# A change to a kernel

A Trainium2 kernel in raw Bass. Each change is traced through the code before it is run; then its result is given, and at the end why.

## The inputs

From the reference program:

~~~python
kernel_name = 'mk_recurrent_d1_jaxref_r4_dee1c3'
_drawn_inputs = setup_inputs
def setup_inputs(seed: int=0):
    np.random.seed(seed)
    _w = jnp.asarray
    def _L0_attn_setup():
        import jax, jax.numpy as jnp
        import numpy as np
        B, S, H = (4, 512, 512)
        key = jax.random.key(seed)
        k1, k2, k3 = jax.random.split(key, 3)
        xav_qkv = float(np.sqrt(6.0 / (H + 3 * H)))
        xav_out = float(np.sqrt(6.0 / (H + H)))
        return {'hidden_states': jax.random.normal(k1, (B, S, H), dtype=jnp.float32), 'w_qkv': jax.random.uniform(k2, (3 * H, H), minval=-xav_qkv, maxval=xav_qkv, dtype=jnp.float32), 'b_qkv': jnp.zeros((3 * H,), dtype=jnp.float32), 'w_out': jax.random.uniform(k3, (H, H), minval=-xav_out, maxval=xav_out, dtype=jnp.float32), 'b_out': jnp.zeros((H,), dtype=jnp.float32)}
    _L0_attn_in = _L0_attn_setup()
    def _L0_ffn_setup():
        import jax, jax.numpy as jnp
        import numpy as np
        TOP_K = 2
        EPS = 1e-06
        key = jax.random.key(seed)
        ks = jax.random.split(key, 5)
        B, S, D, E = (4, 512, 512, 8)
        sd = 1.0 / np.sqrt(D)
        return {'x': jax.random.normal(ks[0], (B, S, D), jnp.float32), 'router_w': jax.random.normal(ks[1], (D, E), jnp.float32) * sd, 'router_b': jnp.zeros((E,), jnp.float32), 'expert_w': jax.random.normal(ks[2], (E, D, D), jnp.float32) * sd, 'expert_b': jnp.zeros((E, D), jnp.float32), 'proj_w': jax.random.normal(ks[3], (D, D), jnp.float32) * sd, 'proj_b': jnp.zeros((D,), jnp.float32), 'norm_w': jnp.ones((D,), jnp.float32)}
    _L0_ffn_in = _L0_ffn_setup()
    _d = {'L0_attn_hidden_states': _L0_attn_in['hidden_states'], 'L0_attn_w_qkv': _L0_attn_in['w_qkv'], 'L0_attn_b_qkv': _L0_attn_in['b_qkv'], 'L0_attn_w_out': _L0_attn_in['w_out'], 'L0_attn_b_out': _L0_attn_in['b_out'], 'L0_ffn_router_w': _L0_ffn_in['router_w'], 'L0_ffn_router_b': _L0_ffn_in['router_b'], 'L0_ffn_expert_w': _L0_ffn_in['expert_w'], 'L0_ffn_expert_b': _L0_ffn_in['expert_b'], 'L0_ffn_proj_w': _L0_ffn_in['proj_w'], 'L0_ffn_proj_b': _L0_ffn_in['proj_b'], 'L0_ffn_norm_w': _L0_ffn_in['norm_w']}
    _x0 = _d['L0_attn_hidden_states']
    _d['L0_attn_hidden_states'] = jax.random.normal(jax.random.fold_in(jax.random.key(seed), 1), (2, 1024, 512), dtype=_x0.dtype)
    del _x0
    return _d
def setup_inputs(seed=0):
    import zlib
    import numpy as np
    out = dict(_drawn_inputs(seed))
    spreads = {'L0_attn_b_qkv': (0.0, 0.1),
     'L0_attn_b_out': (0.0, 0.1),
     'L0_ffn_router_b': (0.0, 0.446),
     'L0_ffn_expert_b': (0.0, 0.8),
     'L0_ffn_proj_b': (0.0, 0.387),
     'L0_ffn_norm_w': (1.0, 0.2)}
    factors = {}
    for name, (base, spread) in spreads.items():
        noise = np.random.default_rng([zlib.crc32(name.encode()), seed]).standard_normal(out[name].shape)
        drawn = base * np.exp(spread * noise) if base else spread * noise
        out[name] = jnp.asarray(drawn.astype(out[name].dtype))
    for name, factor in factors.items():
        out[name] = (out[name] * factor).astype(out[name].dtype)
    return out
~~~

## The kernel

This version passes the check below. Parts that the changes do not touch are left out, as marked.

~~~python
from contextlib import ExitStack
import concourse.bass as bass
from concourse import mybir
P = 128
F32 = mybir.dt.float32
F32R = mybir.dt.float32r
I32 = mybir.dt.int32
ALU = mybir.AluOpType
ACT = mybir.ActivationFunctionType
AX = mybir.AxisListType
ds = bass.ds
LN_EPS = 1e-5
# ... lines 13 to 16 left out
        self.eng, self.sem, self.base, self.k, self.total = eng, sem, 0, 0, 0
# ... lines 18 to 21 left out
    def enter(self, turn, steps):
        self.total = self.base + self.k
        self.base, self.k, self.steps = self.total + turn * steps, 0, steps
    def leave(self, turns):
        assert self.k == self.steps, (self.k, self.steps)
        self.base, self.k = self.total + turns * self.steps, 0
def gated_attention_moe(nc, x, w_qkv, b_qkv, w_out_t, b_out, router_w, router_b,
                        expert_w, expert_b, proj_w, proj_b, norm_w, out):
    B, S, D = x.shape
    E = router_w.shape[1]
    T = B * S
    KC = D // P
    G = T // P
    GB = S // P
    QB = 4
# ... lines 37 to 45 stand in the diff
    x_v = x.rearrange("b (t p) h -> b p t h", p=P)
    x_g = x.rearrange("b (t p) h -> (b t) p h", p=P)
# ... lines 48 to 62 stand in the diff
    U = {}
    for k in ([("v", 0, t) for t in range(GB)]
              + [u for i in range(NB) for u in [("t", 0, i, n) for n in range(KC)]
# ... lines 66 to 72 left out
        U[k] = len(U)
# ... lines 74 to 77 left out
    with ExitStack() as ctx:
        def sb(name, shape, dt=F32, stack=ctx):
            return stack.enter_context(nc.sbuf_tensor(name, shape, dt))
        def sem(name):
            return ctx.enter_context(nc.semaphore(name))
        def sems(name, n):
            return [sem(f"{name}{i}") for i in range(n)]
        def bank(k):
            return ab[:, U[k] % 2, :]
        ident = sb("ident", [P, P])
        ones = sb("ones", [P, P])
        tri = sb("tri", [P, P])
# ... lines 90 to 100 stand in the diff
        stats = sb("stats", [P, G, 6])
# ... lines 102 to 106 left out
        rw = sb("rw", [P, KC, NP])
# ... lines 108 to 110 left out
        w1 = sb("w1", [P, G])
# ... lines 112 to 120 stand in the diff
        st_h = sb("st_h", [P, 2, KC, P], F32R)
        st_l = sb("st_l", [P, 2, KC, P], F32R)
        with ExitStack() as a:
            nw1 = sb("nw1", [P, 2, KC, D], F32R, a)
        xb = sb("xb", [P, GB, D])
        wraw = xb[:, :, :].rearrange("p (a c) n -> p a c n", a=2)
        gate1 = xb
        nw1_rows = nw1[:, :, :, :].rearrange("p a c n -> p (a c) n").bitcast(F32)
        xn = sb("xn", [P, 2, D])
# ... lines 130 to 146 left out
        with ExitStack() as a:
            raw = [sb(f"raw_{n}", [P, KC, D], F32, a) for n in ("q", "k", "v", "o")]
        with ExitStack() as a:
            bt_h = sb("bt_h", [P, KC, QB * P], F32R, a)
# ... lines 151 to 160 stand in the diff
            pw_h = sb("pw_h", [P, KC, D], F32R, a)
# ... lines 162 to 175 left out
            yy0 = sb("yy0", [P, 4, D], F32, a)
# ... lines 177 to 190 left out
        rows = (xn[:, 0, :], xn[:, 1, :], xg[:, 0, :], xg[:, 1, :])
# ... lines 192 to 195 left out
        wq_h, wq_l = t_h, t_l
        wk_h, wk_l = (v[:, :, :, :].rearrange("p a c n -> p (a c n)").rearrange("p (c n) -> p c n", c=KC)
                      for v in (pt_h, pt_l))
        bias_rows = prob[0:2, 0:2 * D]
# ... lines 200 to 205 left out
        sc = ctx.enter_context(nc.psum_tensor("sc", [P, 2, 2, 512], F32))
        tp = ctx.enter_context(nc.psum_tensor("tp", [P, 2, KC, P], F32))
        ab = ctx.enter_context(nc.psum_tensor("ab", [P, 2, D], F32))
# ... lines 209 to 211 left out
        rw_in = sem("rw_in")
# ... lines 213 to 217 left out
        const = sem("const")
# ... lines 219 to 231 left out
        xn_st = sems("xn_st", 4)
        t_done = sem("t_done")
# ... lines 234 to 239 left out
        ab_full = sem("ab_full")
# ... lines 241 to 245 left out
        ptr_done = sem("ptr_done")
        pt_hi = sem("pt_hi")
        pt_lo = sem("pt_lo")
        so_st = sems("so_st", 2)
# ... lines 250 to 252 left out
        gate_d = sem("gate_d")
# ... lines 254 to 264 stand in the diff
        e_lo = sem("e_lo")
        w_hi = sem("w_hi")
# ... lines 267 to 273 stand in the diff
        silu_d = sem("silu_d")
        y_st = sems("y_st", 2)
# ... lines 276 to 278 left out
        r0_in = sems("r0_in", 4)
        r1_in = sems("r1_in", 2)
# ... lines 281 to 301 left out
        o0_st = sems("o0_st", 4)
        o1_st = sems("o1_st", 2)
# ... lines 304 to 320 stand in the diff
            high, low = (W[:, e, 0, c, :], W[:, e, 1, c, :]) if e < E else (pw_h[:, c, :], pw_l[:, c, :])
            return k, wraw[:, k % 2, c, :], high, low
# ... lines 323 to 371 left out
        def _(sp):
            sp.sem_inc(so_st[0], 16)
            sp.sem_inc(so_st[1], 16)
            for c in range(KC):
                sp.dma_start(raw[2][:, c, :], wqkv_v[2][:, c, :]).then_inc(vo_in[c], 16)
                sp.dma_start(raw[3][:, c, :], wout_v[:, c, :]).then_inc(vo_in[c], 16)
                w = slice(2 * c, 2 * c + 2)
                sp.dma_start(xb[:, w, :], x_v[0][:, w, :]).then_inc(x_in[c], 16)
            for n in (0, 1):
# ... lines 381 to 392 stand in the diff
                    for k in range(E):
# ... lines 394 to 432 stand in the diff
                sp.dma_start(x0[:, p % 2, :], x_g[p]).then_inc(x0_in[p % 2], 16)
            def load_x1(j):
# ... lines 435 to 461 stand in the diff
                load_s(p)
                load_x0(p)
            sp.wait_ge(g_t, ROWS)
# ... lines 465 to 490 left out
        def _(pool):
# ... lines 492 to 497 left out
            pool.affine_select(out=tri[:, :], in_=ones[:, :], compare_op=ALU.is_gt, fill=0.0,
                               base=0, pattern=[[1, P]], channel_multiplier=-1).then_inc(const, 1)
            pool.iota(rank8[:, :, :], [[0, G], [-1, E]], base=E, channel_multiplier=0,
                      allow_small_or_imprecise_dtypes=True).then_inc(const, 1)
            pool.iota(thr[:, :, :], [[0, E], [P, G]], base=0, channel_multiplier=0,
# ... lines 503 to 517 stand in the diff
            for h in range(2):
                w = slice(h * GB // 2, (h + 1) * GB // 2)
                pool.dma_start(xb1[:, w, :], x_v[1][:, w, :]).then_inc(x1_in[h], 16)
            for m in range(4):
# ... lines 522 to 524 left out
                pool.tensor_tensor(low[:, c, :], raw[m // 2][:, c, :], high[:, c, :], ALU.subtract).then_inc(qk_split, 1)
            pool.wait_ge(st1_done, 1)
            batch_stats(pool, link, 1)
# ... lines 528 to 571 stand in the diff
                    for pos, y in ((pos1, y1), (pos2, y2)):
                        pool.indirect_dma_start(y[:, q, :], None, y_d,
                                                bass.IndirectOffsetOnAxis(pos[:, GB * s + p:GB * s + p + 1], 0))\
# ... lines 575 to 638 left out
        def _(act):
# ... lines 640 to 701 left out
            nc.scalar.copy(lt[0], sc[0:2 * NP, 0, :, :].rearrange("p a n -> p (a n)")).then_inc(lt_out, 1)
            t_hi(0, 0, 0)
            act.wait_ge(rt_done, 3)
# ... lines 705 to 712 stand in the diff
                    act.wait_ge(mw_st, 16)
                act.wait_ge(*raw_in(k))
                nc.scalar.copy(W[:, e, 0, :, :], wraw[:, k % 2, :, :]).then_inc(e_hi, 1)
            def attention_block(i):
# ... lines 717 to 719 left out
                def pt_split(j):
                    act.wait_ge(ptr_done, 1 + QB * i + j + 1)
                    nc.scalar.copy(pt_h[:, j % 2, :, :], tp[:, :, :, :].rearrange("p a c n -> p (a c) n"))\
                        .then_inc(pt_hi, 1)
# ... lines 724 to 731 stand in the diff
# ... lines 732 to 736 left out
# ... lines 737 to 744 stand in the diff
                nc.scalar.activation(yt[:, h, :], yt[:, h, :], ACT.Silu).then_inc(silu_d, 1)
            def w_high(m):
                k, whole, high, _ = halves(m)
                act.wait_ge(*raw_in(k))
                nc.scalar.copy(high, whole).then_inc(w_hi, 1)
            def load_next(k):
                act.wait_ge(w_lo, 2 * (k - 1 - EARLY))
                load_raw(act, k)
            act.wait_ge(s_done, GB)
            for m in range(AHEAD):
# ... lines 755 to 779 stand in the diff
# ... lines 780 to 797 left out
            def gate(p):
                act.wait_ge(r_done, p + 1)
                for s in range(2):
                    act.wait_ge(z_done, 2 * p + s + 1)
# ... lines 802 to 809 stand in the diff
# ... lines 810 to 830 left out
        def _(dve):
# ... lines 832 to 869 left out
            def fold_low(n):
# ... lines 871 to 873 left out
                vec.tensor_tensor(l[:, k, :], sc[:, k // 2, k % 2, :], h[:, k, :], ALU.subtract).then_inc(fold_l, 1)
            def fold_value_bias():
                dve.wait_ge(vecs, 1)
# ... lines 877 to 883 stand in the diff
                link(vec.tensor_reduce(rw[:, :, E], two(1), AX.X, ALU.add))
                vec.tensor_reduce(rb_bc[:, E:E + 1], ab[:, 0, 4 * KC:5 * KC], AX.X, ALU.add).then_inc(pre_done, 1)
                link(vec.tensor_copy(rw_hl[:, :, 0, :], rw[:, :, :]))
                vec.tensor_tensor(rw_hl[:, :, 1, :], rw[:, :, :], rw_hl[:, :, 0, :], ALU.subtract).then_inc(pre_done, 1)
                dve.wait_ge(pre_done, 4)
            def choose():
# ... lines 890 to 947 left out
                for onehot, pos in ((wide(1), pos1), (wide(3), pos2)):
# ... lines 949 to 959 stand in the diff
                vec.tensor_tensor(st_l[:, h, :, :], tp[:, h, :, :], st_h[:, h, :, :], ALU.subtract).then_inc(g_lo, 1)
            def w_low(m):
                _, whole, high, low = halves(m)
                dve.wait_ge(w_hi, m + 1)
                vec.tensor_tensor(low, whole, high, ALU.subtract).then_inc(w_lo, 1)
# ... lines 965 to 999 left out
# ... lines 1000 to 1016 stand in the diff
                dve.wait_ge(s_done, n + 1)
                link(vec.tensor_reduce(small[:, at, 0:1], sc[:, n % 2, :, :], AX.XY, ALU.max, negate=True))
# ... lines 1019 to 1021 left out
            def attention_block(i, routing=None, tail=False):
# ... lines 1023 to 1034 left out
                def attn_out(j):
                    a = QB * i + j
                    dve.wait_ge(ab_full, U["a", 0, a] + 1)
                    link(vec.reciprocal(small[:, 4 + j, 3:4], small[:, 4 + j, 2:3]))
                    dve.wait_ge(so_st[j % 2], 16 * (a // 2) + 16)
                    vec.scalar_tensor_tensor(so[:, j % 2, :], bank(("a", 0, a)), small[:, 4 + j, 3:4], sbias[:, :],
# ... lines 1041 to 1070 stand in the diff
            attention_block(0, routing=choose())
            for i in range(1, NB):
                attention_block(i, tail=i == NB - 1)
            def add_bias(i, h, first=False):
                e = dve.value_load(texp[0:1, ds(i, 1)], min_val=0, max_val=E - 1)
                dve.wait_ge(ab_full, U["e", 0] + i + 1)
                if not first:
                    dve.wait_ge(y_st[h], 8 * (i - h))
# ... lines 1079 to 1102 stand in the diff
                    dve.wait_ge(y_in[q], 32 * (p // 2 + 1))
                    vec.scalar_tensor_tensor(y1[:, q, :], y2[:, q, :], w2[:, GB * s + p:GB * s + p + 1], y1[:, q, :],
                                             ALU.mult, ALU.add).then_inc(c_done, 1)
# ... lines 1106 to 1128 left out
            def attn_fin(j):
# ... lines 1130 to 1136 left out
                if j < GB - 1:
                    vec.scalar_tensor_tensor(so1[:, j % 2, :], bank(("a", 1, j)), small[:, at, 3:4], sbias[:, :],
                                             ALU.mult, ALU.add).then_inc(ab_read, 1)
                    dve.wait_ge(ab_read, 2 + U["a", 1, j] + 1)
                    vec.tensor_tensor(so1[:, j % 2, :], so1[:, j % 2, :], gate1[:, j, :], ALU.mult).then_inc(m1_done, 1)
                else:
                    link(vec.scalar_tensor_tensor(so1[:, j % 2, :], bank(("a", 1, j)), small[:, at, 3:4], gate1[:, j, :],
                                                  ALU.mult, ALU.mult))
# ... lines 1145 to 1152 stand in the diff
            combine(1)
# ... lines 1154 to 1193 left out
        def _(pe):
            def product(dst, lh, ll, rh, rl, start, stop):
                nc.tensor.matmul(dst, lh, rh, start=start, stop=False)
                nc.tensor.matmul(dst, lh, rl, start=False, stop=False)
                return nc.tensor.matmul(dst, ll, rh, start=False, stop=stop)
            def transpose_tile(src, h):
                for c in range(KC):
# ... lines 1201 to 1220 stand in the diff
            pe.wait_ge(pre, 1 + KC)
            def bias_of_values(c):
                return nc.tensor.matmul(ab[:, 1, :], bvb[:, c, :], raw[3][:, c, :], start=(c == 0), stop=(c == KC - 1))
            def bias_products():
                pe.wait_ge(bc_done, 1)
                for m, (high, low) in enumerate(((wk_h, wk_l), (wq_h, wq_l))):
# ... lines 1227 to 1229 left out
                    for c in range(1, KC):
                        last = nc.tensor.matmul(ab[0:2, m, :], bc_hl[:, m, c, :], high[:, c, :],
                                                start=False, stop=(c == KC - 1))
                last.then_inc(vecs, 1)
# ... lines 1234 to 1246 stand in the diff
                for c in range(KC):
# ... lines 1248 to 1253 left out
                    last = product(bank(("v", b, t)), left_h, left_l, right_h[:, c, :], right_l[:, c, :],
                                   c == 0, c == KC - 1)
# ... lines 1256 to 1263 stand in the diff
                high, low = (xt_h, xt_l) if b == 0 else (bt_h, bt_l)
                keys = slice(m * 512, (m + 1) * 512) if b == 0 else slice(0, 512)
                dst = sc[:, b, m, :]
# ... lines 1267 to 1276 left out
            def turn_logits():
                pe.wait_ge(lt_out, 2)
                dst = tp[:, 0, :, :].rearrange("p c n -> p (c n)")
                for g in range(G):
                    last = nc.tensor.transpose(dst[:, 2 * NP * g:2 * NP * (g + 1)],
                                               lt[g // GB][:, g % GB * P:(g % GB + 1) * P], ident[0:2 * NP, 0:2 * NP])
                last.then_inc(lt_back, 1)
            def key_weights(b, i, n):
                pe.wait_ge(ab_read, U["t", b, i, n] + 1)
# ... lines 1286 to 1296 stand in the diff
            bias_of_values(2)
# ... lines 1298 to 1337 left out
            def count_chosen():
                pe.wait_ge(a_done, 1)
                chosen = route[:, 4, :, :].rearrange("p g e -> p (g e)")
                for m, w in enumerate((tri, ones)):
# ... lines 1342 to 1357 stand in the diff
                i, q = j // QB, slice(j % QB * P, (j % QB + 1) * P)
# ... lines 1359 to 1373 left out
            def attention_block(i, route_here=False, tail=False):
# ... lines 1375 to 1393 left out
                turn_probs(0)
# ... lines 1395 to 1412 stand in the diff
            def expert(i, h):
                e = pe.value_load(texp[0:1, ds(i, 1)], min_val=0, max_val=E - 1)
                pe.wait_ge(g_lo, i + 1)
                pe.wait_ge(ab_read, U["e", 0] + i + 1)
                for c in range(KC):
                    rh = W[:, ds(e, 1), 0, c, :].rearrange("p a n -> p (a n)")
                    rl = W[:, ds(e, 1), 1, c, :].rearrange("p a n -> p (a n)")
                    last = product(ab[:, (U["e", 0] + h) % 2, :], st_h[:, h, c, :], st_l[:, h, c, :], rh, rl,
                                   c == 0, c == KC - 1)
# ... lines 1422 to 1447 stand in the diff
                pe.wait_ge(c_done, 2 * p + 2)
                if p == 0:
                    pe.wait_ge(g_lo, ROWS)
# ... lines 1451 to 1500 left out
def kernel(**inputs):
# ... lines 1502 to 1506 left out
    D = x.shape[-1]
# ... lines 1508 to 1528 left out
~~~

## The check

Each version is built for the chip and then run in the instruction-level simulator with its race detector on. The run must end, and the outputs must be finite and agree with the reference within bounds. A version can fail by a data race, a semaphore race, a deadlock, NaN or inf, wrong values, a read of memory that it has not written, or a refusal by the build. The simulator fills memory that was never written with NaN and refuses most reads of bytes that still belong to an earlier tile.

## Change 1, to the kernel above

~~~diff
--- before.py
+++ after.py
@@ -37,9 +37,8 @@
     NB = GB // QB
     NP = E + 2
     SLOT_TILES = 2 * T // P + E - 1
-    EVEN = SLOT_TILES + SLOT_TILES % 2
     LAST = SLOT_TILES - 1
-    SPLITS = (2, E - 1, 0, 1, 3, 4, 5, 6, E)
+    SPLITS = (2, 0, E - 1, 1, 3, 4, 5, 6, E)
     EARLY = 4
     SCALE = float(D) ** -0.5
     assert D == KC * P == 512 and GB == NB * QB == 2 * KC and B == 2
@@ -48,15 +47,17 @@
     out_g = out.rearrange("b (t p) h -> (b t) p h", p=P)
     wqkv_v = w_qkv.rearrange("(w c p) h -> w p c h", w=3, p=P)
     wout_v = w_out_t.rearrange("(c p) n -> p c n", p=P)
-    expert_v = expert_w.rearrange("e (c p) f -> e p c f", p=P)
+    expert_v = expert_w.rearrange("e (p c) f -> e p c f", p=P)
     proj_v = proj_w.rearrange("(c p) f -> p c f", p=P)
-    xn_d = nc.dram_tensor("xn_scratch", (T, D), F32).ap()
+    rows_d = nc.dram_tensor("rows_scratch", (SLOT_TILES * P + T, D), F32).ap()
     s_d = nc.dram_tensor("s_scratch", (S, D), F32).ap()
     y_d = nc.dram_tensor("y_scratch", (SLOT_TILES * P, D), F32).ap()
     nw_d = nc.dram_tensor("nw_scratch", (2 * KC, P, D), F32).ap()
     mw_d = nc.dram_tensor("mw_scratch", (2 * KC, P, D), F32).ap()
-    xn_g = xn_d.rearrange("(g p) h -> g p h", p=P)
-    xn_t = xn_d.rearrange("(g p) h -> p g h", p=P)
+    rows_g = rows_d.rearrange("(i p) h -> i p h", p=P)
+    rows_t = rows_d.rearrange("(i p) h -> p i h", p=P)
+    rows_q = rows_d.rearrange("(i r s) (a f) -> i a s r f", r=4, s=32, a=4)
+    slots_d = rows_d[0:SLOT_TILES * P, :]
     nw_v, mw_v = (v.rearrange("(a c) p n -> p a c n", a=2) for v in (nw_d, mw_d))
     s_g = s_d.rearrange("(g p) h -> g p h", p=P)
     y_g = y_d.rearrange("(g p) h -> g p h", p=P)
@@ -90,11 +91,6 @@
         rank8 = sb("rank8", [P, G, E])
         thr = sb("thr", [P, E, G])
         slot_i = sb("slot_i", [P, SLOT_TILES, E])
-        ids = sb("ids", [P, G])
-        lane = sb("lane", [P, P])
-        tile_no = sb("tile_no", [P, EVEN])
-        at_row = sb("at_row", [P, 2, G])
-        at_tile = sb("at_tile", [P, 2, G])
         logits = sb("logits", [P, G, NP])
         bcols = sb("bcols", [P, 3, KC])
         tb = sb("tb", [P, KC])
@@ -112,9 +108,7 @@
         w2 = sb("w2", [P, G])
         pos1 = sb("pos1", [P, G], I32)
         pos2 = sb("pos2", [P, G], I32)
-        token = sb("token", [P, SLOT_TILES], I32)
         texp = sb("texp", [P, SLOT_TILES], I32)
-        idx = sb("idx", [P, 8], I32)
         idv = sb("idv", [P, 1], I32)
         with ExitStack() as a:
             xs = sb("xs", [P, 4, D], F32, a)
@@ -151,10 +145,8 @@
             bt_l = sb("bt_l", [P, KC, QB * P], F32R, a)
             xb1 = sb("xb1", [P, GB, D], F32, a)
         xbs = (xb, xb1)
-        with ExitStack() as a:
-            row_hot = sb("row_hot", [P, 2, G, P], F32R, a)
-            tile_hot = sb("tile_hot", [P, 2, G, EVEN], F32R, a)
-            in_tile = sb("in_tile", [P, 2, G, EVEN], F32, a)
+        sent_rows = xb1
+        zeros = xn[:, 0:1, :]
         with ExitStack() as a:
             W = sb("W", [P, E, 2, KC, D], F32R, a)
             bias_e = sb("bias_e", [P, E, D], F32, a)
@@ -254,11 +246,10 @@
         gate_e = sem("gate_e")
         routed = sem("routed")
         pl = sem("pl")
-        row_eq = sem("row_eq")
-        tile_eq = sem("tile_eq")
-        hot = sem("hot")
-        tab = sem("tab")
-        tab_read = sem("tab_read")
+        zero_set = sem("zero_set")
+        zero_in = sem("zero_in")
+        send_in = sems("send_in", GB)
+        sent = sems("sent", GB)
         we_in = sems("we_in", 2)
         wr_in = sems("wr_in", 2)
         e_hi = sem("e_hi")
@@ -267,7 +258,6 @@
         w_lo = sem("w_lo")
         be_in = sem("be_in")
         xg_in = sems("xg_in", 4)
-        own_in = sems("own_in", 4)
         g_t = sem("g_t")
         g_hi = sem("g_hi")
         g_lo = sem("g_lo")
@@ -304,17 +294,21 @@
         block = ctx.enter_context(nc.Block())
         BY_POOL = 6
         LATE = 2 * (len(SPLITS) - EARLY)
+        EARLY_AT = ((0, 2), (0, 3), (1, 0), (1, 3))
         AHEAD = 4
         LOOPED = (SLOT_TILES - 1) // 4 * 4
         y_stored = [16 * len(range(h, SLOT_TILES, 2)) for h in range(2)]
         PEEL = E
         FOLDS = (2, 0, 1, 3)
         ROWS = SLOT_TILES + GB
+        def home(g):
+            return SLOT_TILES + (g + GB if g < GB else g - GB)
         def raw_in(k):
             return (we_in[k % 2], 16 * (k // 2 + 1)) if k < BY_POOL else (wr_in[k % 2], 16 * ((k - BY_POOL) // 2 + 1))
         def load_raw(eng, k):
             e = SPLITS[k]
-            eng.dma_start(wraw[:, k % 2, :, :], expert_v[e] if e < E else proj_v).then_inc(raw_in(k)[0], 16)
+            eng.dma_start(wraw[:, k % 2, :, :], expert_v[e] if e < E else proj_v, max_dma_last_dim=4 * D)\
+                .then_inc(raw_in(k)[0], 16)
         def halves(m):
             k, c = EARLY + m // 2, slice(m % 2 * KC // 2, (m % 2 + 1) * KC // 2)
             e = SPLITS[k]
@@ -381,12 +375,31 @@
                 sp.dma_start(raw[n][:, :, :], wqkv_v[n]).then_inc(qk_in[n], 16)
             def store_row(g):
                 sp.wait_ge(xn_ready, g + 1)
-                sp.dma_start(xn_g[g], xs[:, g % 4, :]).then_inc(xn_st[g % 4], 16)
+                sp.dma_start(rows_g[home(g)], xs[:, g % 4, :]).then_inc(xn_st[g % 4], 16)
             for g in range(G):
                 store_row(g)
             sp.wait_ge(fold_l, 2 * KC)
             sp.dma_start(nw_v, nw[:, :, :, :].bitcast(F32)).then_inc(nw_st, 16)
             sp.dma_start(mw_v, mw[:, :, :, :].bitcast(F32)).then_inc(mw_st, 16)
+            def load_to_send(g):
+                if g >= GB:
+                    sp.wait_ge(sent[g % GB], 32)
+                sp.dma_start(sent_rows[:, g % GB, :], rows_g[home(g)]).then_inc(send_in[g % GB], 16)
+            def load_tile(i, q):
+                for a in range(4):
+                    sp.dma_start(rows[q][32 * a:32 * (a + 1), :].rearrange("p (r f) -> p r f", r=4),
+                                 rows_q[ds(i, 1), a, :, :, :].rearrange("o s r f -> s (o r) f")).then_inc(xg_in[q], 16)
+            def load_next(i, q):
+                sp.wait_ge(g_t, i - 3)
+                load_tile(i, q)
+            for q in range(4):
+                sp.wait_ge(xn_st[q], 4 * G)
+            for g in range(GB):
+                load_to_send(g)
+            sp.wait_ge(zero_set, 1)
+            for n in range(3):
+                w = slice(n * SLOT_TILES // 3, (n + 1) * SLOT_TILES // 3)
+                sp.dma_start(rows_t[:, w, :], zeros.to_broadcast([P, w.stop - w.start, D])).then_inc(zero_in, 16)
             for j in range(GB):
                 if j == QB + 1:
                     sp.wait_ge(s_done, GB)
@@ -394,39 +407,48 @@
                         sp.dma_start(bias_e[:, k, :], expert_b[k:k + 1, :].to_broadcast([P, D])).then_inc(be_in, 16)
                 sp.wait_ge(ab_read, 2 + U["a", 0, j] + 1)
                 sp.dma_start(s_g[j], so[:, j % 2, :]).then_inc(so_st[j % 2], 16)
+                if 1 <= j <= 3:
+                    for g in range(GB + 2 * j - 2, GB + 2 * j if j < 3 else G):
+                        load_to_send(g)
+                if j == QB + 1:
+                    for g in range(GB):
+                        sp.wait_ge(sent[g], 64)
+                    for i in range(2):
+                        load_tile(i, i)
+                if j == QB + 2:
+                    sp.wait_ge(ptr_done, 1 + GB)
+                    for i in range(2, 4):
+                        load_tile(i, i)
+            for i in range(4, 8):
+                load_next(i, i % 4)
             def store_y(i, h):
                 sp.wait_ge(silu_d, i + 1)
                 sp.dma_start(y_g[ds(i, 1), :, :].rearrange("a p n -> p (a n)"), yt[:, h, :])\
                     .then_inc(y_st[h], 16)
-            def load_row(i):
-                sp.wait_ge(g_t, i - 3)
-                sp.dma_start(rows[i % 4], xn_g[GB + i - SLOT_TILES]).then_inc(own_in[i % 4], 16)
             for i in range(PEEL):
                 store_y(i, i % 2)
+                load_next(i + 8, i % 4)
             sp.wait_ge(w_lo, LATE)
             sp.wait_ge(nw_st, 16)
-            with sp.Fori(PEEL // 2, PEEL // 2 + KC) as i:
-                for h in range(2):
-                    store_y(2 * i + h, h)
-                    k = 2 * i + h - PEEL
+            with sp.Fori(PEEL // 4, PEEL // 4 + KC // 2) as i:
+                for q in range(4):
+                    store_y(4 * i + q, q % 2)
+                    load_next(4 * i + q + 8, q)
+                    k = 4 * i + q - PEEL
                     sp.dma_start(nw1_rows[:, ds(k, 1), :], nw_d[ds(k, 1), :, :].rearrange("a p n -> p a n"))\
                         .then_inc(nw_in, 16)
-            with sp.Fori(PEEL // 2 + KC, LOOPED // 2) as i:
-                for h in range(2):
-                    store_y(2 * i + h, h)
-            load_row(SLOT_TILES)
-            load_row(SLOT_TILES + 1)
-            store_y(LAST - 2, (LAST - 2) % 2)
-            load_row(SLOT_TILES + 2)
-            store_y(LAST - 1, (LAST - 1) % 2)
-            load_row(SLOT_TILES + 3)
-            load_row(SLOT_TILES + 4)
+            with sp.Fori(PEEL // 4 + KC // 2, LOOPED // 4) as i:
+                for q in range(4):
+                    store_y(4 * i + q, q % 2)
+                    load_next(4 * i + q + 8, q)
+            for i in range(LOOPED, LAST):
+                store_y(i, i % 2)
+                load_next(i + 8, i % 4)
             store_y(LAST, LAST % 2)
-            load_row(SLOT_TILES + 5)
             def load_key_weights(k):
                 sp.dma_start(mw1_rows[:, k, :], mw_d[k]).then_inc(mw_in, 16)
             def load_residual(p):
-                sp.dma_start(yy0[:, p % 4, :], xn_g[p]).then_inc(r0_in[p % 4], 16)
+                sp.dma_start(yy0[:, p % 4, :], rows_g[home(p)]).then_inc(r0_in[p % 4], 16)
             def load_s(p):
                 sp.dma_start(s0[:, p % 2, :], s_g[p]).then_inc(s0_in[p % 2], 16)
             def load_x0(p):
@@ -435,27 +457,19 @@
                 sp.dma_start(x1[:, j % 2, :], x_g[GB + j]).then_inc(xo1_in[j % 2], 16)
             sp.wait_ge(ab_full, U["e", LAST] + 1)
             sp.wait_ge(mw_st, 16)
-            for k in range(2):
-                load_key_weights(k)
-            load_row(SLOT_TILES + 6)
-            for k in range(2, 5):
-                load_key_weights(k)
-            load_row(SLOT_TILES + 7)
-            for k in range(5, 2 * KC):
+            for k in range(2 * KC):
                 load_key_weights(k)
             for q in range(2):
                 sp.wait_ge(y_st[q], y_stored[q])
             sp.dma_start(pb_bc[:, :], proj_b.rearrange("(a n) -> a n", a=1).to_broadcast([P, D])).then_inc(vec2_in, 16)
             sp.dma_start(nrm_bc[:, :], norm_w.rearrange("(a n) -> a n", a=1).to_broadcast([P, D])).then_inc(vec2_in, 16)
-            for q in range(4):
-                sp.wait_ge(xn_st[q], 4 * G)
             for p in range(2):
                 load_residual(p)
             sp.wait_ge(ab_full, U["v", 1, GB - 1] + 1)
-            sp.dma_start(gate1[:, 0:2, :], xn_t[:, GB:GB + 2, :]).then_inc(r1_in[0], 16)
+            sp.dma_start(gate1[:, 0:2, :], rows_t[:, home(GB):home(GB + 2), :]).then_inc(r1_in[0], 16)
             for p in range(2, 4):
                 load_residual(p)
-            sp.dma_start(gate1[:, 2:GB, :], xn_t[:, GB + 2:G, :]).then_inc(r1_in[1], 16)
+            sp.dma_start(gate1[:, 2:GB, :], rows_t[:, home(GB + 2):home(GB + 2) + GB - 2, :]).then_inc(r1_in[1], 16)
             for q in range(2):
                 sp.wait_ge(so_st[q], 16 + 8 * GB)
             for p in range(2):
@@ -503,15 +517,10 @@
                       allow_small_or_imprecise_dtypes=True).then_inc(const, 1)
             pool.iota(slot_i[:, :, :], [[1, SLOT_TILES], [0, E]], base=0, channel_multiplier=0,
                       allow_small_or_imprecise_dtypes=True).then_inc(const, 1)
-            pool.iota(ids[:, :], [[P, G]], base=0, channel_multiplier=1,
-                      allow_small_or_imprecise_dtypes=True).then_inc(const, 1)
-            pool.iota(tile_no[:, :], [[1, EVEN]], base=0, channel_multiplier=0,
-                      allow_small_or_imprecise_dtypes=True).then_inc(const, 1)
-            pool.iota(lane[:, :], [[1, P]], base=0, channel_multiplier=0,
-                      allow_small_or_imprecise_dtypes=True).then_inc(const, 1)
+            pool.memset(zeros, 0.0).then_inc(zero_set, 1)
             link(pool.memset(rw[:, :, :], 0.0))
             link(pool.memset(rb_bc[:, :], 0.0))
-            pool.dma_start(rw[:, :, 0:E], router_w.rearrange("(c p) e -> p c e", p=P)).then_inc(rw_in, 16)
+            pool.dma_start(rw[:, :, 0:E], router_w.rearrange("(p c) e -> p c e", p=P)).then_inc(rw_in, 16)
             pool.dma_start(rb_bc[:, 0:E], router_b.rearrange("(a n) -> a n", a=1).to_broadcast([P, E]))\
                 .then_inc(rw_in, 16)
             pool.wait_ge(vecs, 1)
@@ -528,44 +537,24 @@
             pool.wait_ge(xn_ready, G)
             for k in range(2):
                 load_raw(pool, k)
-            def number_tiles(n):
-                pool.wait_ge(tile_eq, n + 1)
-                pool.tensor_tensor(tile_hot[:, n, :, :], in_tile[:, n, :, :],
-                                   ids[:, :].unsqueeze(2).to_broadcast([P, G, EVEN]), ALU.mult).then_inc(hot, 1)
-            def early_low(k):
+            def early_low(k, c):
                 e = SPLITS[k]
                 pool.wait_ge(e_hi, k + 1)
-                pool.tensor_tensor(W[:, e, 1, :, :], wraw[:, k % 2, :, :], W[:, e, 0, :, :], ALU.subtract)\
-                    .then_inc(e_lo, 1)
-                pool.wait_ge(e_lo, k + 1)
-                load_raw(pool, k + 2)
-            for k in range(2):
-                number_tiles(k)
-            for k in range(3):
-                early_low(k)
-            def gather(i, q):
-                link(pool.tensor_copy(idx[:, q:q + 1], token[:, ds(i, 1)]))
-                pool.nop(nofuse=True)
-                pool.indirect_dma_start(rows[q], None, xn_d,
-                                        bass.IndirectOffsetOnAxis(idx[:, q:q + 1], 0)).then_inc(xg_in[q], 16)
-            for q in range(4):
-                pool.wait_ge(xn_st[q], 4 * G)
-            pool.wait_ge(tab_read, 1)
-            gather(0, 0)
-            gather(1, 1)
-            early_low(3)
-            pool.wait_ge(ptr_done, 1 + GB)
-            gather(2, 2)
-            gather(3, 3)
-            with pool.Fori(0, LOOPED // 4 - 1) as i:
-                link.enter(i, 4)
-                for q in range(4):
-                    pool.wait_ge(g_t, 4 * i + q + 1)
-                    gather(4 * i + q + 4, q)
-            link.leave(LOOPED // 4 - 1)
-            for i in range(LOOPED, SLOT_TILES):
-                pool.wait_ge(g_t, i - 3)
-                gather(i, i % 4)
+                pool.tensor_tensor(W[:, e, 1, c, :], wraw[:, k % 2, c, :], W[:, e, 0, c, :], ALU.subtract).then_inc(e_lo, 1)
+                if c == KC - 1:
+                    pool.wait_ge(e_lo, KC * (k + 1))
+                    load_raw(pool, k + 2)
+            pool.wait_ge(zero_in, 48)
+            pool.wait_ge(routed, 1)
+            for g in range(G):
+                pool.wait_ge(send_in[g % GB], 16 * (g // GB + 1))
+                for pos in (pos1, pos2):
+                    pool.indirect_dma_start(slots_d, bass.IndirectOffsetOnAxis(pos[:, g:g + 1], 0),
+                                            sent_rows[:, g % GB, :], None).then_inc(sent[g % GB], 16)
+                if g < 3 * KC:
+                    early_low(g // KC, g % KC)
+            for c in range(KC):
+                early_low(3, c)
             def gather_pair(p):
                 for s in range(2):
                     q = 2 * (p % 2) + s
@@ -705,8 +694,11 @@
             nc.scalar.copy(lt[1], sc[0:2 * NP, 1, :, :].rearrange("p a n -> p (a n)")).then_inc(lt_out, 1)
             def early_high(k):
                 e = SPLITS[k]
-                if e < 2:
-                    act.wait_ge(tab, 1)
+                if e == 0:
+                    act.wait_ge(routed, 1)
+                elif e == 1:
+                    for g in range(GB):
+                        act.wait_ge(sent[g], 64)
                 elif e == 2:
                     act.wait_ge(nw_st, 16)
                 else:
@@ -724,8 +716,8 @@
                 for j in range(QB):
                     if j >= 1:
                         pt_split(j - 1)
-                    if i == NB - 1:
-                        early_high(j)
+                    if (i, j) in EARLY_AT:
+                        early_high(EARLY_AT.index((i, j)))
                     act.wait_ge(mx, QB * i + j + 1)
                     act.wait_ge(ptr_done, QB * i + j + 1)
                     nc.scalar.activation(prob[:, :], sc[:, j % 2, :, :].rearrange("p a n -> p (a n)"), ACT.Exp,
@@ -737,8 +729,10 @@
                 pt_split(QB - 1)
             for i in range(NB):
                 attention_block(i)
-            def g_split(i, h):
+            def g_split(i, h, first=False):
                 act.wait_ge(g_t, i + 1)
+                if not first:
+                    act.wait_ge(ab_full, U["e", 0] + i - 1)
                 nc.scalar.copy(st_h[:, h, :, :], tp[:, h, :, :]).then_inc(g_hi, 1)
             def silu(i, h):
                 act.wait_ge(ab_read, 2 + U["e", 0] + i + 1)
@@ -755,25 +749,29 @@
                 w_high(m)
                 if m == 1:
                     load_next(BY_POOL)
-                    g_split(0, 0)
-            act.wait_ge(ab_full, U["e", 0])
+                    g_split(0, 0, True)
+                    g_split(1, 1, True)
             for i in range(PEEL):
-                g_split(i + 1, (i + 1) % 2)
-                if 1 <= i <= LATE - AHEAD:
-                    w_high(i + AHEAD - 1)
+                g_split(i + 2, i % 2)
                 silu(i, i % 2)
+                if i < LATE - AHEAD:
+                    w_high(i + AHEAD)
                 if i in (0, 2):
                     load_next(BY_POOL + 1 + i // 2)
             with act.Fori(PEEL // 2, LOOPED // 2) as i:
                 for h in range(2):
-                    g_split(2 * i + h + 1, 1 - h)
+                    g_split(2 * i + h + 2, h)
                     silu(2 * i + h, h)
-            for i in range(LOOPED, SLOT_TILES):
-                g_split(i + 1, (i + 1) % 2)
-                silu(i, i % 2)
             def own_split(i):
                 act.wait_ge(g_t, i + 1)
+                act.wait_ge(ab_full, U["e", min(i - 2, LAST)] + 1)
                 nc.scalar.copy(row_split(i)[0], tp[:, i % 2, :, :]).then_inc(g_hi, 1)
+            for i in range(LOOPED, SLOT_TILES):
+                if i + 2 < SLOT_TILES:
+                    g_split(i + 2, i % 2)
+                else:
+                    own_split(i + 2)
+                silu(i, i % 2)
             def c_split(p):
                 act.wait_ge(tp_full, TU["c", p] + 1)
                 nc.scalar.copy(st_h[:, :, :, :], tp[:, :, :, :]).then_inc(tp_hi, 1)
@@ -802,8 +800,8 @@
                     nc.scalar.activation(summed(p, s), summed(p, s), ACT.Silu,
                                          scale=small[:, 2, 2 * p + s:2 * p + s + 1]).then_inc(g_done, 1)
             for t in range(GB):
-                if t + 1 < GB:
-                    own_split(SLOT_TILES + t + 1)
+                if t + 2 < GB:
+                    own_split(SLOT_TILES + t + 2)
                 v_hi(1, t)
             act.wait_ge(first_done, 2)
             c_split(0)
@@ -877,7 +875,7 @@
                 vec.tensor_tensor(sbias[:, :], ab[:, 1, :], bo_bc, ALU.add).then_inc(pre_done, 1)
             def fold_biases():
                 dve.wait_ge(rw_in, 32)
-                dve.wait_ge(const, 9)
+                dve.wait_ge(const, 6)
                 dve.wait_ge(vecs, 3)
                 two = lambda m: ab[:, 0, 2 * KC * m:2 * KC * (m + 1)].rearrange("p (c a) -> p c a", a=2)
                 vec.tensor_reduce(tb[:, :], two(0), AX.X, ALU.add).then_inc(pre_done, 1)
@@ -949,11 +947,6 @@
                     link(vec.tensor_tensor(wide(8), wide(7), onehot, ALU.mult))
                     link(vec.tensor_reduce(row(1), wide(8), AX.X, ALU.add))
                     link(vec.tensor_copy(pos[:, :], row(1)))
-                    at, n = row(2).bitcast(I32), (0 if pos is pos1 else 1)
-                    link(vec.tensor_scalar(at, pos[:, :], P - 1, None, ALU.bitwise_and))
-                    link(vec.tensor_copy(at_row[:, n, :], at))
-                    link(vec.tensor_scalar(at, pos[:, :], P.bit_length() - 1, None, ALU.logical_shift_right))
-                    link(vec.tensor_copy(at_tile[:, n, :], at))
                 dve.sem_inc(routed, 1)
             def g_low(i, h):
                 dve.wait_ge(g_hi, i + 1)
@@ -1000,17 +993,12 @@
             fold_low(KC + 3)
             for g in range(GB + QB, G):
                 lo(g)
-            def mark_slots(n):
-                vec.tensor_tensor(in_tile[:, n, :, :], tile_no[:, :].unsqueeze(1).to_broadcast([P, G, EVEN]),
-                                  at_tile[:, n, :].unsqueeze(2).to_broadcast([P, G, EVEN]), ALU.is_equal)\
-                    .then_inc(tile_eq, 1)
-                vec.tensor_tensor(row_hot[:, n, :, :], lane[:, :].unsqueeze(1).to_broadcast([P, G, P]),
-                                  at_row[:, n, :].unsqueeze(2).to_broadcast([P, G, P]), ALU.is_equal)\
-                    .then_inc(row_eq, 1)
-            def read_table():
-                dve.wait_ge(tab, 1)
-                vec.tensor_copy(token[:, :], tp[:, 0, :, :].rearrange("p c n -> p (c n)")[:, 0:SLOT_TILES])\
-                    .then_inc(tab_read, 1)
+            def turn(i, q, j, first=False):
+                dve.wait_ge(xg_in[q], 64 * (j + 1))
+                if not first:
+                    dve.wait_ge(g_lo, i - 1)
+                vec.transpose(tp[:, q % 2, :, :].rearrange("p c (r s) -> p c r s", r=4),
+                              rows[q].rearrange("p (r q c) -> p c r q", r=4, c=KC)).then_inc(g_t, 1)
             def row_max(n):
                 at = 4 + n % QB
                 key = logits[:, n, E:E + 1]
@@ -1041,30 +1029,30 @@
                                              ALU.mult, ALU.add).then_inc(ab_read, 1)
                 row_max(QB * i)
                 go_on()
-                if tail:
-                    mark_slots(0)
                 row_max(QB * i + 1)
                 go_on()
-                if tail:
-                    mark_slots(1)
                 pt_low(0)
                 row_max(QB * i + 2)
                 go_on()
                 pt_low(1)
                 attn_out(0)
-                if tail:
-                    read_table()
                 row_max(QB * i + 3)
                 go_on()
                 pt_low(2)
                 attn_out(1)
                 pt_low(3)
                 if tail:
+                    dve.wait_ge(pt_lo, 1 + GB)
+                    turn(0, 0, 0, True)
+                    turn(1, 1, 0, True)
                     w_low(0)
                     w_low(1)
                 attn_out(2)
                 if tail:
                     g_low(0, 0)
+                    turn(2, 2, 0)
+                    g_low(1, 1)
+                    turn(3, 3, 0)
                     w_low(2)
                     w_low(3)
                 attn_out(3)
@@ -1079,24 +1067,30 @@
                 vec.tensor_tensor(yt[:, h, :], ab[:, (U["e", 0] + h) % 2, :],
                                   bias_e[:, ds(e, 1), :].rearrange("p a n -> p (a n)"), ALU.add).then_inc(ab_read, 1)
             for i in range(PEEL):
-                g_low(i + 1, (i + 1) % 2)
                 if i < 2:
                     dve.wait_ge(so_st[i], 16 + 8 * GB)
                     dve.wait_ge(be_in, 16 * E)
                 add_bias(i, i % 2, i < 2)
-                if 1 <= i <= LATE - AHEAD:
-                    w_low(i + AHEAD - 1)
-            with dve.Fori(PEEL // 2, LOOPED // 2) as i:
-                for h in range(2):
-                    g_low(2 * i + h + 1, 1 - h)
-                    add_bias(2 * i + h, h)
-            for i in range(LOOPED, SLOT_TILES):
-                g_low(i + 1, (i + 1) % 2)
-                add_bias(i, i % 2)
+                g_low(i + 2, i % 2)
+                turn(i + 4, i % 4, i // 4 + 1)
+                if i < LATE - AHEAD:
+                    w_low(i + AHEAD)
+            with dve.Fori(PEEL // 4, LOOPED // 4) as i:
+                for q in range(4):
+                    add_bias(4 * i + q, q % 2)
+                    g_low(4 * i + q + 2, q % 2)
+                    turn(4 * i + q + 4, q, i + 1)
             def own_low(i):
                 high, low = row_split(i)
                 dve.wait_ge(g_hi, i + 1)
                 vec.tensor_tensor(low, tp[:, i % 2, :, :], high, ALU.subtract).then_inc(g_lo, 1)
+            for i in range(LOOPED, SLOT_TILES):
+                add_bias(i, i % 2)
+                if i + 2 < SLOT_TILES:
+                    g_low(i + 2, i % 2)
+                else:
+                    own_low(i + 2)
+                turn(i + 4, i % 4, i // 4 + 1)
             def combine(p):
                 for s in range(2):
                     q = 2 * (p % 2) + s
@@ -1145,8 +1139,11 @@
                     dve.wait_ge(fin1, 1)
                     vec.tensor_tensor(so1[:, j % 2, :], so1[:, j % 2, :], x1[:, j % 2, :], ALU.add).then_inc(o1_last, 1)
             for t in range(GB):
-                if t + 1 < GB:
-                    own_low(SLOT_TILES + t + 1)
+                if t + 2 < GB:
+                    own_low(SLOT_TILES + t + 2)
+                if t + 4 < GB:
+                    i = SLOT_TILES + t + 4
+                    turn(i, i % 4, i // 4)
                 v_lo(1, t)
                 if t == 4:
                     combine(0)
@@ -1201,20 +1198,12 @@
                     last = nc.tensor.transpose(tp[:, h, c, :], src[:, c * P:(c + 1) * P], ident[:, :])
                 return last
             pe.sem_inc(ptr_done, 1)
-            def turn_rows(i, q, j, first=False):
-                pe.wait_ge(xg_in[q], 16 * (j + 1))
-                if not first:
-                    pe.wait_ge(g_lo, i - 1)
-                transpose_tile(rows[q], q % 2).then_inc(g_t, 1)
-            def turn_own(i):
-                t = i - SLOT_TILES
-                pe.wait_ge(own_in[i % 4], 16 * (t // 4 + 1))
-                pe.wait_ge(g_lo, i - 1)
-                transpose_tile(rows[i % 4], i % 2).then_inc(g_t, 1)
+            def every_fourth(row, n):
+                return row.rearrange("p (q c) -> p c q", c=KC)[:, n, :]
             for c in range(KC):
                 pe.wait_ge(vo_in[c], 32)
                 for n in range(KC):
-                    last = nc.tensor.matmul(sc[:, n // 2, n % 2, :], raw[2][:, c, n * P:(n + 1) * P], raw[3][:, c, :],
+                    last = nc.tensor.matmul(sc[:, n // 2, n % 2, :], every_fourth(raw[2][:, c, :], n), raw[3][:, c, :],
                                             start=(c == 0), stop=(c == KC - 1))
                     if c == KC - 1:
                         last.then_inc(fold, 1)
@@ -1234,13 +1223,16 @@
             def turn_biases():
                 pe.wait_ge(rows_out, 1)
                 for n in range(2 * KC):
-                    nc.tensor.transpose(ab[:, 0, 2 * n:2 * n + 2], bias_rows[:, n * P:(n + 1) * P], ident[0:2, 0:2])
+                    nc.tensor.transpose(ab[:, 0, 2 * n:2 * n + 2],
+                                        every_fourth(bias_rows[:, n // KC * D:(n // KC + 1) * D], n % KC), ident[0:2, 0:2])
                 nc.tensor.matmul(ab[:, 0, 4 * KC:5 * KC], ones[:, :], prod, start=True, stop=True).then_inc(vecs, 1)
             def turn(g):
                 pe.wait_ge(xn_ready, g + 1)
                 if g >= 2:
                     pe.wait_ge(lo_done, g - 1)
-                transpose_tile(xs[:, g % 4, :], g % 2).then_inc(t_done, 1)
+                for c in range(KC):
+                    last = nc.tensor.transpose(tp[:, g % 2, c, :], every_fourth(xs[:, g % 4, :], c), ident[:, :])
+                last.then_inc(t_done, 1)
             def values(b, t):
                 pe.wait_ge(ab_read, U["v", b, t] + 1)
                 right_h, right_l = (nw_h, nw_l) if b == 0 else (nw1[:, 0, :, :], nw1[:, 1, :, :])
@@ -1256,8 +1248,7 @@
                 last.then_inc(ab_full, 1)
             def fold_keys(n):
                 for c in range(KC):
-                    w = slice(n * P, (n + 1) * P)
-                    last = product(sc[:, n // 2, n % 2, :], wq_h[:, c, w], wq_l[:, c, w],
+                    last = product(sc[:, n // 2, n % 2, :], every_fourth(wq_h[:, c, :], n), every_fourth(wq_l[:, c, :], n),
                                    wk_h[:, c, :], wk_l[:, c, :], c == 0, c == KC - 1)
                 last.then_inc(fold, 1)
             def logit_rows(b, m):
@@ -1286,11 +1277,10 @@
                 q = slice(i * (QB * P), (i + 1) * (QB * P))
                 left, right = ((mw, mw1)[b], ((xt_h, xt_l), (xt1_h, xt1_l))[b])
                 for c in range(KC):
-                    w = slice(n * P, (n + 1) * P)
-                    last = product(bank(("t", b, i, n)), left[:, 0, c, w], left[:, 1, c, w],
+                    last = product(bank(("t", b, i, n)), every_fourth(left[:, 0, c, :], n), every_fourth(left[:, 1, c, :], n),
                                    right[0][:, c, q], right[1][:, c, q], c == 0, c == KC - 1)
                 last.then_inc(ab_full, 1)
-            pe.wait_ge(const, 9)
+            pe.wait_ge(const, 6)
             bias_of_values(0)
             bias_of_values(1)
             turn(0)
@@ -1342,16 +1332,6 @@
                     dst = tp[:, m, :, :].rearrange("p c n -> p (c n)")[:, 0:G * E]
                     last = nc.tensor.matmul(dst, w[:, :], chosen, start=True, stop=True)
                 last.then_inc(cnt, 1)
-            def make_table():
-                pe.wait_ge(pt_lo, 1 + GB - 2)
-                dst = tp[:, 0, :, :].rearrange("p c n -> p (c n)")[:, 0:EVEN]
-                for n in range(2):
-                    pe.wait_ge(row_eq, n + 1)
-                    pe.wait_ge(hot, n + 1)
-                    for g in range(G):
-                        last = nc.tensor.matmul(dst, row_hot[:, n, g, :], tile_hot[:, n, g, :],
-                                                start=(n == 0 and g == 0), stop=(n == 1 and g == G - 1))
-                last.then_inc(tab, 1)
             def scores(b, j):
                 th, tl = ((t_h, t_l), (t1_h, t1_l))[b]
                 kh, kl = ((xt_h, xt_l), (xt1_h, xt1_l))[b]
@@ -1395,18 +1375,11 @@
                 scores(0, QB * i + 2)
                 turn_probs(1)
                 attend_tile(0)
-                if tail:
-                    make_table()
                 scores(0, QB * i + 3)
-                if tail:
-                    pe.wait_ge(tab_read, 1)
                 turn_probs(2)
                 attend_tile(1)
                 turn_probs(3)
                 attend_tile(2)
-                if tail:
-                    pe.wait_ge(pt_lo, 1 + GB)
-                    turn_rows(0, 0, 0, True)
                 attend_tile(3)
             for i in range(NB):
                 attention_block(i, i == 0, i == NB - 1)
@@ -1422,26 +1395,19 @@
                 last.then_inc(ab_full, 1)
             pe.wait_ge(routed, 1)
             for i in range(PEEL):
-                turn_rows(i + 1, (i + 1) % 4, (i + 1) // 4, i == 0)
                 if i == 0:
-                    pe.wait_ge(e_lo, EARLY)
+                    pe.wait_ge(e_lo, KC * EARLY)
                 elif i in SPLITS[EARLY:]:
                     pe.wait_ge(w_lo, 2 * (SPLITS.index(i) + 1 - EARLY))
                 expert(i, i % 2)
             with pe.Fori(PEEL // 4, LOOPED // 4) as i:
                 for q in range(4):
-                    turn_rows(4 * i + q + 1, (q + 1) % 4, i + (q + 1) // 4)
                     expert(4 * i + q, q % 2)
-            for i in range(LOOPED, LAST):
-                turn_rows(i + 1, (i + 1) % 4, (i + 1) // 4)
+            for i in range(LOOPED, SLOT_TILES):
                 expert(i, i % 2)
-            turn_own(SLOT_TILES)
-            expert(LAST, LAST % 2)
             pe.wait_ge(nw_in, 32 * KC)
             for t in range(GB):
                 i = SLOT_TILES + t
-                if t + 1 < GB:
-                    turn_own(i + 1)
                 pe.wait_ge(g_lo, i + 1)
                 values(1, t)
             def turn_comb(p):
~~~

### Trace

1. Hunks in order.
- Constants: `EVEN` goes; `SPLITS` becomes (2, 0, 7, 1, 3, 4, 5, 6, 8).
- DRAM: `rows_scratch` of SLOT_TILES*P + T rows replaces `xn_scratch`; `expert_v` becomes `(p c)`.
- SBUF: table tensors go; `sent_rows = xb1`, `zeros = xn[:, 0:1, :]`.
- Semaphores: `zero_set`, `zero_in`, `send_in`, `sent` come; table semaphores and `own_in` go.
- Helpers: `EARLY_AT`, `home`, `max_dma_last_dim` on raw loads.
- SP: stores go to `home(g)`; `load_to_send`, `load_tile`, `load_next`, zero fill; `load_row` goes; the store loops carry tile loads.
- Pool: memset of zeros, scatters instead of gathers, `early_low` by chunk, `router_w` as `(p c)`.
- ACT: early splits move; `g_split` and `own_split` run two ahead and wait on `ab_full`.
- DVE: slot table goes; `turn` transposes into `tp`, four tiles ahead.
- PE: `every_fourth` operands; row turning and `make_table` go; `const` 9 becomes 6.

2. Numbers. x is (2, 1024, 512), so T=2048, G=16, GB=8, NB=2, KC=4. SLOT_TILES = 32+7 = 39, LAST=38, LOOPED = 38//4*4 = 36, PEEL=8, ROWS=47. `rows_d` has 39*128+2048 = 7040 rows, 55 tiles. `home` gives batch 1 tiles 39..46 and batch 0 tiles 47..54, in bounds.

3. Does the new feature order agree? `load_tile` puts X[32r+s, 128a+f] at partition 32a+s, column 128r+f. With f=4q+c, a blockwise 32x32 transpose gives partition 32a+q, chunk c, column 32r+s. That is feature 4p+c, which is what `(p c)` in `expert_v` and `router_w` expects. The fold products use `every_fourth(..., n)`, giving output rows 4p+n, and `key_weights` does the same. The projection keeps `(c p)` with `transpose_tile`, so it matches itself.

4. Is a DVE transpose legal here? Output is fp32 in PSUM, a 4-byte write, and the Trainium skill's VectorE page describes 32x32 blocks only, which the layout suits. Its table lists SBUF as destination, and it does not say that a PSUM destination is refused. Some risk stays open.

5. Zero fill and scatter. `zero_set` precedes three DMAs covering tiles 0..12, 13..25, 26..38, for 48 on `zero_in`. Pool waits for 48 and `routed` before scattering. `xn[:, 0]` is next written by `load_tile(0, 0)`, after all `sent[g]` reach 64, so the zero reads are finished. Any earlier uses of `xn` would lie in left-out lines.

6. Reuse of `sent_rows`. SP waits `xn_st[q]` at 64, four stores of 16 each, before reading rows back. `load_to_send(8)` waits `sent[0]` at 32, both scatters of tile 0, so no increment of a later tile can fill that count. The ranges at j=1, 2, 3 are 8..9, 10..11, 12..15: all 16 tiles are covered. W[:, 1] overlays `xb1`; `early_high` with e=1 waits all `sent` at 64.

7. Can the early part lock? ACT at (0,3) waits `routed`, which DVE reaches through `choose` in block 0; the last printed `go_on` follows `row_max(3)`, which needs scores 3, and PE needs only exp of earlier j for that. The split of `choose` is left out. Pool at g=8 waits `e_hi` 3, from ACT at (1,0), whose raw k=2 was requested after `early_low(0, 3)` at g=3. ACT at (1,3) waits for every scatter, and SP supplied the last loads at j=3. No cycle on the printed lines.

8. Tail of block 1. SP at j=5 loads tiles 0, 1 after `attn_out(1)`; DVE turns them next. SP at j=6 loads 2, 3 after `attn_out(2)`; DVE then does `g_low(0, 0)`, `turn(2)`, `g_low(1, 1)`, `turn(3)`. `turn(2)` rewrites `tp[:, 0]` with g_lo at 1, after both readers. SP loads 4..7 at g_t 1..4.

9. Steady state. At tile i, DVE does `add_bias(i)`, `g_low(i + 2)`, `turn(i + 4)`, which needs g_lo = i+3, just reached. ACT overwrites `st_h[i % 2]` after `ab_full` shows expert i done. Late weights: m = 4..9 at i = 0..5; expert 6 waits `w_lo` 8, reached at DVE i=3. e_lo totals 16 = `KC * EARLY`. These hold.

10. Are all turned tiles loaded? Turns: 0..3 in the tail, 4..11 in PEEL, the Fori over 2..8 gives 12..39, then i = 36, 37, 38 gives 40, 41, 42. In the GB loop `if t + 4 < GB` gives i = 43, 44, 45, 46. So 47 turns, equal to ROWS.
Loads on SP: 0..3, then `range(4, 8)`, then PEEL gives 8..15. `sp.Fori(PEEL // 4, PEEL // 4 + KC // 2)` is 2..3, tiles 8..15, loads 16..23. `sp.Fori(..., LOOPED // 4)` is 4..8, tiles 16..35, loads 24..43. `for i in range(LOOPED, LAST)` is 36, 37: loads 44 and 45. Then comes `store_y(LAST, LAST % 2)` alone.
Load 46 appears nowhere.

11. Could another line supply it? The printed SP code runs on from `store_y(LAST...)` to `load_key_weights` and the residual loads; none calls `load_tile`. In the old version `xg_in` was raised only by `gather`, now removed, and left-out lines are unchanged by the diff. The old code loaded eight own rows, SLOT_TILES to SLOT_TILES+7, so the eighth is really needed.

12. Consequence. `turn(46, 2, 11)` runs `dve.wait_ge(xg_in[2], 64 * (j + 1))` = 768. Tiles with q=2 that are loaded are 2, 6, ..., 42: eleven, for 704. DVE stops at t=3, before `v_lo(1, 3)`. ACT waits g_t 47 in `own_split(46)`, PE waits for values, and SP stops at or before `sp.wait_ge(g_t, ROWS)`. Nobody can raise `xg_in[2]`.

13. Weighing. The missing 46th tile load stalls every schedule. Nothing earlier on the printed lines shows a race, and the PSUM transpose and unseen uses of `xn` are only possibilities. The forecast is a hang late in the run, in the batch 1 value phase.

Verdict before the run: it deadlocks (chance of passing: 3 in 100).

### Result

The version deadlocked.

~~~text
DeadlockException: Deadlock detected!
simulate(): machine quiescent with 29 timeline(s) still parked — deadlock:
  core 0 I-1721: parked on SemWait { wait: SyncWait { sync_type: semaphore, id: 191, ant_name: Some("g_t"), wait_mode: sem_ge_imm, wait_value: Some(47), wait_reg: None }, receive_overhead_ns: 4 }
  core 0 I-2696: parked on SemWait { wait: SyncWait { sync_type: semaphore, id: 189, ant_name: Some("xg_in2"), wait_mode: sem_ge_imm, wait_value: Some(768), wait_reg: None }, receive_overhead_ns: 11 }
  core 0 I-5180: parked on SemWait { wait: SyncWait { sync_type: semaphore, id: 144, ant_name: Some("ab_read"), wait_mode: sem_ge_imm, wait_value: Some(69), wait_reg: None }, receive_overhead_ns: 29 }
  core 0 I-626: parked on SemWait { wait: SyncWait { sync_type: semaphore, id: 142, ant_name: Some("ab_full"), wait_mode: sem_ge_imm, wait_value: Some(71), wait_reg: None }, receive_overhead_ns: 0 }
  core 0 I-982: parked on SemWait { wait: SyncWait { sync_type
~~~

## Trying a fix

Step 10 found this fault and step 12 its stall: `xg_in2` parked at 768 is `turn(46, 2, 11)`, and `g_t` at 47 is a waiter behind it. `LAST` was left without its `load_next`; the repair must supply that tile.

~~~diff
--- before.py
+++ after.py
@@ -446,4 +446,5 @@
                 load_next(i + 8, i % 4)
             store_y(LAST, LAST % 2)
+            load_next(LAST + 8, LAST % 4)
             def load_key_weights(k):
                 sp.dma_start(mw1_rows[:, k, :], mw_d[k]).then_inc(mw_in, 16)
~~~

The added call loads tile 46, which is `home(15)`, into `rows[2]`. Its four DMAs bring `xg_in[2]` to 768. It waits for `g_t` at 43, so `turn(42)` has finished with that buffer, and that turn needs no later SP line. The loads now total 47, equal to `ROWS`. The batch 1 tail has not run yet, so a race or wrong value could still show there, but its printed waits look consistent. Chance of passing: 83 in 100.

The patched version passed the check.

The run confirms that the missing load was the only thing stopping this version in the simulator; the patched version was not run on a chip. The patch cures the fault: tile 46 is now read, and the wait on its slot is met rather than loosened. It gives up no part of the change. Running the loop before it to `SLOT_TILES`, in place of the separate last store, would mend it too.

## Why change 1 failed

The code's arithmetic decides the case: a wait for a count is met only if the increments already made and those that can still be issued together reach it. Before the change, `load_row` supplied all eight own rows one call at a time, the last after the final expert. A chip would be harmed too: the Trainium skill's page "Debugging Trainium Hangs" lists an unsatisfiable semaphore wait as a cause of hangs (not run on a chip).

The trace in hindsight. Steps 10 to 12 decided it, and they hold. Step 13 misnames the missing load as the "46th", where the earlier steps have it right: it is tile 46, the 47th of 47. The patched version passes. That settles in the simulator and the build the doubts of step 4 (DVE transpose into PSUM), step 5 (earlier uses of `xn`) and step 7 (the unseen split of `choose`). Whether the chip accepts that transpose stays open, since the Trainium skill's VectorE page lists SBUF as its destination. Steps 5 and 7 rested partly on left-out lines. Step 12 left SP's place loose, "at or before"; the `ab_full` wait in the message fits the earlier wait, the one before the `gate1` load.

To carry over. When loads are issued a fixed distance ahead of their use, list the tile numbers each prologue, loop and tail loads against those the consumer waits for, and compare the last wait value with the total increments on that slot's semaphore.
